# A change to a kernel

A Trainium2 kernel in Tile for eight cores. Each change is traced through the code before it is run; then its result is given, and at the end why.

## The inputs

From the reference program:

~~~python
kernel_name = 'mk_seq_postln_d1_jaxref_r4_c802eb'
_drawn_inputs = setup_float32
def setup_float32(seed: int=0):
    np.random.seed(seed)
    _w = jnp.asarray
    def _L0_attn_setup():
        import jax, jax.numpy as jnp
        import numpy as np
        import math
        D_MODEL = 512
        NUM_HEADS = 16
        HEAD_DIM = D_MODEL // NUM_HEADS
        key = jax.random.key(0)
        k_x, k_wqkv, k_bqkv, k_wo, k_bo = jax.random.split(key, 5)
        B, S = (2, 512)
        scale = 1.0 / math.sqrt(D_MODEL)
        return {'x': jax.random.normal(k_x, (B, S, D_MODEL), dtype=jnp.float32), 'w_qkv': jax.random.normal(k_wqkv, (3 * D_MODEL, D_MODEL), dtype=jnp.float32) * scale, 'b_qkv': jax.random.normal(k_bqkv, (3 * D_MODEL,), dtype=jnp.float32) * 0.01, 'w_out': jax.random.normal(k_wo, (D_MODEL, D_MODEL), dtype=jnp.float32) * scale, 'b_out': jax.random.normal(k_bo, (D_MODEL,), dtype=jnp.float32) * 0.01}
    _L0_attn_in = _L0_attn_setup()
    def _L0_ffn_setup():
        import jax, jax.numpy as jnp
        import numpy as np
        @jax.custom_vjp
        def ste_sign(x):
            return jnp.sign(x)
        def _ste_fwd(x):
            return (jnp.sign(x), None)
        def _ste_bwd(_, g):
            return (g,)
        ste_sign.defvjp(_ste_fwd, _ste_bwd)
        D_MODEL = 512
        D_HIDDEN = 2048
        key = jax.random.key(0)
        k_x, k_up, k_dn = jax.random.split(key, 3)
        x = jax.random.normal(k_x, (2, 512, D_MODEL), dtype=jnp.float32)
        up_weight = jax.random.normal(k_up, (D_HIDDEN, D_MODEL), dtype=jnp.float32) * 0.02
        down_weight = jax.random.normal(k_dn, (D_MODEL, D_HIDDEN), dtype=jnp.float32) * 0.02
        up_scale = jnp.ones((D_HIDDEN,), dtype=jnp.float32)
        down_scale = jnp.ones((D_MODEL,), dtype=jnp.float32)
        output_scale = jnp.ones((1,), dtype=jnp.float32)
        return {'x': x, 'up_weight': up_weight, 'down_weight': down_weight, 'up_scale': up_scale, 'down_scale': down_scale, 'output_scale': output_scale}
    _L0_ffn_in = _L0_ffn_setup()
    _d = {'L0_attn_x': _L0_attn_in['x'], 'L0_attn_w_qkv': _L0_attn_in['w_qkv'], 'L0_attn_b_qkv': _L0_attn_in['b_qkv'], 'L0_attn_w_out': _L0_attn_in['w_out'], 'L0_attn_b_out': _L0_attn_in['b_out'], 'L0_ffn_up_weight': _L0_ffn_in['up_weight'], 'L0_ffn_down_weight': _L0_ffn_in['down_weight'], 'L0_ffn_up_scale': _L0_ffn_in['up_scale'], 'L0_ffn_down_scale': _L0_ffn_in['down_scale'], 'L0_ffn_output_scale': _L0_ffn_in['output_scale']}
    _x0 = _d['L0_attn_x']
    _d['L0_attn_x'] = jax.random.normal(jax.random.fold_in(jax.random.key(0), 1), (2, 1024, 512), dtype=_x0.dtype)
    del _x0
    return _d
def setup_float32(seed=0):
    import zlib
    import numpy as np
    out = dict(_drawn_inputs(seed))
    spreads = {'L0_ffn_up_scale': (1.0, 0.2), 'L0_ffn_down_scale': (1.0, 0.2)}
    factors = {'L0_attn_b_qkv': 6.112, 'L0_attn_b_out': 6.961}
    for name, (base, spread) in spreads.items():
        noise = np.random.default_rng([zlib.crc32(name.encode()), seed]).standard_normal(out[name].shape)
        drawn = base * np.exp(spread * noise) if base else spread * noise
        out[name] = jnp.asarray(drawn.astype(out[name].dtype))
    for name, factor in factors.items():
        out[name] = (out[name] * factor).astype(out[name].dtype)
    return out
def setup_inputs():
    return {k: jnp.asarray(v).astype(jnp.bfloat16) for k, v in setup_float32(0).items()}
~~~

## The kernel

This version passes the check below.

~~~python
import math
import concourse.bass as bass
import concourse.tile as tile
from concourse import mybir
from concourse.libnrt import (
    PhysicalAddress,
    get_dma_mask_from_physical,
    logical_to_physical_core_id,
)
F32 = mybir.dt.float32
BF16 = mybir.dt.bfloat16
ACT = mybir.ActivationFunctionType
ALU = mybir.AluOpType
ENG = mybir.EngineType
T = 1024
HD = 32
EPS = 1e-5
DN0, WSZ = 2048, 4096
NORM2 = 60.0 * math.sqrt(HD)
def input_shard_spec():
    four = ("core_b", "hbm")
    return {
        "L0_attn_x": ("core_a", None, None),
        "L0_attn_w_out": (None, four),
        "L0_ffn_up_weight": (four, None),
        "L0_ffn_down_weight": (None, four),
        "L0_ffn_up_scale": (four,),
    }
def _phys(arm, rank):
    lg = arm.logical - arm.logical % 8 + rank
    return logical_to_physical_core_id(lg, arm.node_id_4, trn_type="TRN2")
def _transfers(arm, jobs):
    me = _phys(arm, arm.logical % 8)
    b = arm.logical % 8 // 4 * 4
    places = {_phys(arm, b + i) for i in range(4)}
    taken, out = 0, []
    for e, moves, per, sem in jobs:
        pd = me ^ e
        assert pd in places
        free = get_dma_mask_from_physical(me, pd) & ~taken
        mine = [i for i in range(16) if free >> i & 1][:per]
        assert len(mine) == per
        mask = sum(1 << i for i in mine)
        taken |= mask
        pa = PhysicalAddress.from_phys(pd)
        pieces = [
            ([src], [bass.Dst(dst, rid=pa.rid, pnc=pa.pnc, write_sem=sem)]) for src, dst in moves
        ]
        if len(pieces) == 1:
            (srcs, (dst,)) = pieces[0]
            out.append(bass.RemoteDMATransfer(dma_engine_mask=mask, src=srcs[0], dst=dst))
        else:
            out.append(bass.RemoteDMATransfer(dma_engine_mask=mask, pieces=pieces))
    return out
def _to_root(arm, src, dst, per, sem):
    me, pd = _phys(arm, arm.logical % 8), _phys(arm, 0)
    free = get_dma_mask_from_physical(me, pd)
    mask = sum(1 << i for i in [i for i in range(16) if free >> i & 1][:per])
    pa = PhysicalAddress.from_phys(pd)
    return [
        bass.RemoteDMATransfer(
            dma_engine_mask=mask, src=src,
            dst=bass.Dst(dst, rid=pa.rid, pnc=pa.pnc, write_sem=sem),
        )
    ]
def kernel(tc, ins, outs):
    nc = tc.nc
    x = ins["L0_attn_x"]
    wqkv = ins["L0_attn_w_qkv"]
    bqkv = ins["L0_attn_b_qkv"]
    wo = ins["L0_attn_w_out"]
    bo = ins["L0_attn_b_out"]
    up = ins["L0_ffn_up_weight"]
    dn = ins["L0_ffn_down_weight"]
    ups = ins["L0_ffn_up_scale"]
    dns = ins["L0_ffn_down_scale"]
    osc = ins["L0_ffn_output_scale"]
    out = outs[0]
    POOL = [ENG.Pool]
    scale = 1.0 / math.sqrt(HD)
    with (
        tc.sbuf_pool(name="const", bufs=1) as cp,
        tc.sbuf_pool(name="work", bufs=2) as wp,
        tc.psum_pool(name="pss", bufs=2) as pS,
        tc.psum_pool(name="pso", bufs=1) as pO,
        tc.psum_pool(name="pst", bufs=2) as pT,
        tc.manual_schedule(engines={ENG.PE, ENG.Activation, ENG.DVE, ENG.Pool, ENG.SP}),
    ):
        nc.scalar.preload_act_table_set("natural_log_exp_and_others")
        xn = cp.tile([128, 8, 512], BF16, name="xn")
        xv = x[0].rearrange("(t p) d -> p t d", p=128)
        wn = cp.tile([128, 3, 512], BF16, name="wn")
        upn = cp.tile([128, 4, 512], BF16, name="upn")
        dnn = cp.tile([128, 4, 512], BF16, name="dnn")
        won = cp.tile([128, 4, 128], BF16, name="won")
        bqk = cp.tile([128, 2], BF16, name="bqk")
        bv = cp.tile([128, 128], BF16, name="bv")
        bot = cp.tile([128, 512], BF16, name="bot")
        ost = cp.tile([128, 1], BF16, name="ost")
        xr = cp.tile([128, 2, 512], BF16, name="xr")
        usb = cp.tile([128, 512], BF16, name="usb")
        dsb = cp.tile([128, 512], BF16, name="dsb")
        pid = nc.sync.partition_id()
        g = pid % 4
        nc.scalar.dma_start(out=xn[:, 0:2, :], in_=xv[:, 0:2, :])
        nc.scalar.dma_start(out=xn[:, 2:4, :], in_=xv[:, 2:4, :])
        nc.sync.dma_start(
            out=wn[:], in_=wqkv[:].rearrange("(i e) d -> e i d", i=3)[bass.ds(g * 128, 128)]
        )
        with nc.allow_non_contiguous_dma(reason="small vectors"):
            nc.sync.dma_start(
                out=bqk[:], in_=bqkv[:].rearrange("(i p) -> p i", i=3)[bass.ds(g * 128, 128), 0:2]
            )
        nc.sync.dma_start(
            out=bv[:], in_=bqkv[bass.ds(g * 128 + 1024, 128)].unsqueeze(0).to_broadcast([128, 128])
        )
        nc.sync.dma_start(out=usb[:], in_=ups[:].unsqueeze(0).to_broadcast([128, 512]))
        nc.sync.dma_start(out=dsb[:], in_=dns[:].unsqueeze(0).to_broadcast([128, 512]))
        nc.sync.dma_start(out=xn[:, 4:8, :], in_=xv[:, 4:8, :])
        nc.sync.dma_start(
            out=xr[:], in_=x[0].rearrange("(c q) d -> q c d", c=2)[bass.ds(g * 128, 128)]
        )
        nc.sync.dma_start(out=bot[:], in_=bo[:].unsqueeze(0).to_broadcast([128, 512]))
        nc.sync.dma_start(out=ost[:], in_=osc[:].unsqueeze(0).to_broadcast([128, 1]))
        wrm = cp.tile([128, 512], BF16, name="wrm")
        nc.vector.memset(wrm[:], 0.0)
        ident = cp.tile([128, 128], BF16, name="ident")
        nc.vector.memset(ident[:], 1.0)
        nc.gpsimd.affine_select(
            out=ident[:], in_=ident[:], compare_op=ALU.is_equal, fill=0.0, base=0,
            pattern=[[-1, 128]], channel_multiplier=1,
        )
        cmask = cp.tile([128, 128], BF16, name="cmask")
        nc.vector.memset(cmask[:], 1.0)
        nc.gpsimd.affine_select(
            out=cmask[:], in_=cmask[:], compare_op=ALU.is_ge, fill=0.0, base=0,
            pattern=[[1, 128]], channel_multiplier=-1,
        )
        nc.gpsimd.dma_start(out=upn[:], in_=up[:].rearrange("(i p) d -> p i d", p=128))
        nc.gpsimd.dma_start(out=won[:], in_=wo[:].rearrange("(i p) d -> p i d", p=128))
        nc.gpsimd.dma_start(out=dnn[:], in_=dn[:].rearrange("(i p) h -> p i h", p=128))
        ones = cp.tile([128, 32], BF16, name="ones")
        nc.vector.memset(ones[:], 1.0)
        allones = cp.tile([128, 128], BF16, name="allones")
        nc.gpsimd.memset(allones[:], 1.0)
        nmask = cp.tile([128, 2, 128], BF16, name="nmask")
        nc.gpsimd.memset(nmask[:], 0.0)
        for i, sgn_ in enumerate((1, -1)):
            nc.gpsimd.affine_select(
                out=nmask[:, i, :], in_=nmask[:, i, :], compare_op=ALU.is_ge, fill=-1e30, base=0,
                pattern=[[-sgn_, 128]], channel_multiplier=sgn_,
            )
        fine = [cp.tile([128, 1], BF16, name=f"fine{c}") for c in range(2)]
        hsel = cp.tile([128, 2], F32, name="hsel")
        nc.vector.memset(hsel[:], 0.0)
        for j in range(4):
            nc.vector.memset(hsel[32 * j : 32 * j + 32, j % 2 : j % 2 + 1], 1.0)
        blk = cp.tile([128, 2, 32], BF16, name="blk")
        nc.gpsimd.memset(blk[:], 0.0)
        for i in range(2):
            for j in range(4):
                nc.gpsimd.memset(blk[32 * j : 32 * j + 32, i, 4 * i + j : 4 * i + j + 1], 1.0)
        sq = [cp.tile([128, 2, 512], BF16, name=f"sq{c}") for c in range(2)]
        unsafe = [cp.tile([1, 1], mybir.dt.int32, name=f"unsafe{c}") for c in range(2)]
        epst = cp.tile([128, 1], F32, name="epst")
        nc.vector.memset(epst[:], EPS)
        Wo = cp.tile([128, 512], BF16, name="Wo")
        Wor = cp.tile([128, 3, 512], BF16, name="Wor")
        Wm = cp.tile([128, WSZ], BF16, name="Wm")
        Wr = cp.tile([128, 3, WSZ], BF16, name="Wr")
        OTr = [cp.tile([128, 4, 128], BF16, name=f"OTr{c}") for c in range(2)]
        Fin = [[cp.tile([128, 4, 512], BF16, name=f"Fin{c}{b}") for b in range(2)] for c in range(2)]
        for c in range(2):
            for b in range(2):
                nc.vector.memset(Fin[c][b][:].bitcast(F32), 0.0)
        def W(s, lo, hi):
            return Wm[:, lo:hi] if s == 0 else Wr[:, s - 1, lo:hi]
        def WO(s):
            return Wo[:] if s == 0 else Wor[:, s - 1]
        pw = pS.tile([128, 2, 512], F32, name="pw", tag="S")
        for i in range(8):
            nc.tensor.matmul(pw[:, i % 2, :], lhsT=wrm[:, 0:128], rhs=wrm[:], start=True, stop=True)
        with tc.collective(
            replica_groups=[list(range(8))],
            shared_outs=[Wor[:], Wr[:], OTr[0][:], OTr[1][:], *[Fin[c][b][:] for c in range(2) for b in range(2)]],
            sems=12,
        ) as cc:
            s_a1, s_a2, s_a3, s_b1, s_b2, s_b3, *rest = cc.sems
            s_o, s_f = rest[0:2], [rest[2:4], rest[4:6]]
            xT = cp.tile([128, 4, T], BF16, name="xT")
            wT = cp.tile([128, 4, 384], BF16, name="wT")
            QT = cp.tile([128, T], BF16, name="QT")
            KT = [cp.tile([128, T], BF16, name=f"KT{i}") for i in range(2)]
            V = cp.tile([128, 8, 128], BF16, name="V")
            bqkf = cp.tile([128, 2], F32, name="bqkf")
            Kf = cp.tile([128, T], BF16, name="Kf")
            ostf = cp.tile([128, 1], F32, name="ostf")
            xrf = cp.tile([128, 2, 512], F32, name="xrf")
            def x_transpose(c, pool, tag, engines):
                for h in range(2):
                    p = pool.tile([128, 4, 256], BF16, name="pxt", tag=tag)
                    for t in range(2):
                        for k in range(4):
                            nc.tensor.transpose(
                                p[:, k, t * 128 : t * 128 + 128],
                                xn[:, c * 4 + h * 2 + t, k * 128 : k * 128 + 128],
                                ident[:],
                            )
                    lo = c * 512 + h * 256
                    engines[h](out=xT[:, :, lo : lo + 256], in_=p[:])
                    yield
            def run(gen):
                for _ in gen:
                    pass
            def w_transpose(i, eng):
                p = pT.tile([128, 4, 128], BF16, name="pwt", tag="t")
                for k in range(4):
                    nc.tensor.transpose(p[:, k, :], wn[:, i, k * 128 : k * 128 + 128], ident[:])
                eng(out=wT[:, :, i * 128 : i * 128 + 128], in_=p[:])
            def qk_proj(i, c):
                sl = slice(c * 512, c * 512 + 512)
                p = pT.tile([128, 512], F32, name="pqk", tag="t")
                for k in range(4):
                    nc.tensor.matmul(
                        p[:], lhsT=wT[:, k, i * 128 : i * 128 + 128], rhs=xT[:, k, sl],
                        start=k == 0, stop=k == 3,
                    )
                    if k == 1:
                        yield
                if i == 0:
                    nc.vector.tensor_scalar(
                        out=QT[:, sl], in0=p[:], scalar1=bqkf[:, 0:1], scalar2=None, op0=ALU.add
                    )
                else:
                    nc.vector.tensor_scalar(
                        out=Kf[:, sl], in0=p[:], scalar1=bqkf[:, 1:2], scalar2=None, op0=ALU.add
                    )
                    for h in range(2):
                        nc.vector.tensor_scalar(
                            out=KT[h][:, sl], in0=Kf[:, sl], scalar1=hsel[:, h : h + 1], scalar2=None,
                            op0=ALU.mult,
                        )
                yield
            def v_proj(c):
                p = pT.tile([128, 4, 128], F32, name="pv", tag="t")
                for t in range(4):
                    for k in range(4):
                        nc.tensor.matmul(
                            p[:, t, :], lhsT=xT[:, k, c * 512 + t * 128 : c * 512 + t * 128 + 128],
                            rhs=wT[:, k, 256:384], start=k == 0, stop=k == 3,
                        )
                    if t == 1:
                        yield
                nc.vector.tensor_tensor(
                    out=V[:, c * 4 : c * 4 + 4, :], in0=p[:],
                    in1=bv[:].unsqueeze(1).to_broadcast([128, 4, 128]), op=ALU.add,
                )
                yield
            vcopy, acopy = nc.vector.tensor_copy, nc.scalar.copy
            run(x_transpose(0, pS, "S", (vcopy, acopy)))
            w_transpose(0, vcopy)
            w_transpose(1, acopy)
            w_transpose(2, vcopy)
            nc.vector.tensor_copy(out=bqkf[:], in_=bqk[:])
            sgn = [cp.tile([128, 4, 512], BF16, name=f"sgn{i}") for i in range(2)]
            def sign(i):
                nc.scalar.activation(out=sgn[i][:], in_=(upn, dnn)[i][:], func=ACT.Sign)
            sign(0)
            run(qk_proj(0, 0))
            run(qk_proj(1, 0))
            run(v_proj(0))
            def wo_prep():
                p = pT.tile([128, 4, 128], BF16, name="pwo", tag="t")
                for i in range(4):
                    nc.tensor.transpose(p[:, i, :], won[:, i, :], ident[:])
                nc.vector.tensor_copy(out=Wo[:], in_=p[:].rearrange("p a b -> p (a b)"))
                yield
            def sign_prep(w):
                scl = (usb, dsb)[w]
                for k in range(4):
                    p = pT.tile([128, 4, 128], BF16, name="pup", tag="t")
                    for i in range(4):
                        nc.tensor.transpose(p[:, i, :], sgn[w][:, i, k * 128 : k * 128 + 128], ident[:])
                    nc.vector.tensor_tensor(
                        out=Wm[:, w * DN0 + k * 512 : w * DN0 + k * 512 + 512],
                        in0=p[:].rearrange("p a b -> p (a b)"), in1=scl[:], op=ALU.mult,
                    )
                    yield
            def w_direct(s1, s2, src, dst):
                for arm in tc.SwitchCoreId(POOL):
                    cc.remote_dma_fused(
                        _transfers(
                            arm,
                            [
                                (e, [(a, d[:, e - 1]) for a, d in zip(src, dst)], n, s.sem)
                                for e, s, n in ((2, s2, 10), (1, s1, 6))
                            ],
                        )
                    )
            def w_forward(s3, src):
                for arm in tc.SwitchCoreId(POOL):
                    cc.remote_dma_fused(
                        _transfers(arm, [(1, [(a[:, 1], a[:, 2]) for a in src], 16, s3.sem)])
                    )
            OTs = [cp.tile([128, 512], BF16, name=f"OTs{c}") for c in range(2)]
            steps = [(0, kb) for kb in range(4)] + [(1, kb) for kb in range(8)]
            def squares(i, c):
                src = (QT, Kf)[i][:, c * 512 : c * 512 + 512]
                nc.gpsimd.tensor_tensor(out=sq[c][:, i, :], in0=src, in1=src, op=ALU.mult)
            def bound(c):
                pn = pT.tile([128, 128], F32, name="pn", tag="t")
                for i in range(2):
                    for j in range(4):
                        nc.tensor.matmul(
                            pn[32 * j : 32 * j + 32, :], lhsT=blk[:, i, :],
                            rhs=sq[c][:, i, j * 128 : j * 128 + 128], start=i == 0, stop=i == 1,
                            tile_position=(0, 32 * j),
                        )
                mx = wp.tile([128, 1], F32, name="mx")
                nc.vector.reduce_max(out=mx[:], in_=pn[:], axis=mybir.AxisListType.X)
                nc.vector.tensor_scalar(
                    out=fine[c][:], in0=mx[:], scalar1=NORM2, scalar2=None, op0=ALU.is_le
                )
            def flag(c):
                pc = pT.tile([1, 1], F32, name="pc", tag="t")
                for i in range(c + 1):
                    nc.tensor.matmul(
                        pc[:], lhsT=fine[i][:], rhs=ones[:, 0:1], start=i == 0, stop=i == c
                    )
                nc.vector.tensor_scalar(
                    out=unsafe[c][:], in0=pc[:], scalar1=128.0 * (c + 1) - 0.5, scalar2=None,
                    op0=ALU.is_lt,
                )
                return nc.values_load(
                    unsafe[c][:], engines=[ENG.PE, ENG.Activation, ENG.DVE], min_val=0, max_val=1
                )
            def guarded(c, po, pz):
                nk = (c + 1) * 512
                mrow = wp.tile([128, 4, 4], F32, name="mrow")
                for t in range(4):
                    hi = c * 512 + t * 128 + 128
                    q = c * 512 + t * 128
                    for j in range(4):
                        pr, jj = j % 2, j // 2
                        s = pS.tile([128, 2, 512], F32, name="s", tag="S")
                        row = s[:].rearrange("p a b -> p (a b)")
                        for lo in range(0, hi, 512):
                            top = min(lo + 512, hi)
                            nc.tensor.matmul(
                                row[:, lo:top], lhsT=QT[64 * jj : 64 * jj + 64, q : q + 128],
                                rhs=KT[pr][64 * jj : 64 * jj + 64, lo:top],
                                start=True, stop=top < hi,
                            )
                        nc.tensor.matmul(
                            row[:, q:hi], lhsT=ident[:], rhs=nmask[:, 0, :], start=False, stop=True
                        )
                        nc.vector.reduce_max(
                            out=mrow[:, t, j : j + 1], in_=row[:, 0:hi], axis=mybir.AxisListType.X
                        )
                dg = wp.tile([128, 4, 512], BF16, name="dg", bufs=1)
                for t in range(4):
                    for j in range(4):
                        nc.vector.tensor_scalar(
                            out=dg[:, j, t * 128 : t * 128 + 128], in0=ident[:],
                            scalar1=mrow[:, t, j : j + 1], scalar2=-1.0, op0=ALU.mult, op1=ALU.mult,
                        )
                for kb in range(4 * c + 4):
                    off = max(0, kb - 4 * c) * 128
                    w = 512 - off
                    pt = wp.tile([128, 4, 512], BF16, name="pt", bufs=5)
                    for pr in range(2):
                        s = pS.tile([128, 2, 512], F32, name="s", tag="S")
                        for jj in range(2):
                            j = jj * 2 + pr
                            nc.tensor.matmul(
                                s[:, jj, :w],
                                lhsT=KT[pr][64 * jj : 64 * jj + 64, kb * 128 : kb * 128 + 128],
                                rhs=QT[64 * jj : 64 * jj + 64, c * 512 + off : c * 512 + 512],
                                start=True, stop=False,
                            )
                            nc.tensor.matmul(
                                s[:, jj, :w], lhsT=allones[:], rhs=dg[:, j, off:],
                                start=False, stop=kb < 4 * c,
                            )
                            if kb >= 4 * c:
                                nc.tensor.matmul(
                                    s[:, jj, :128], lhsT=ident[:], rhs=nmask[:, 1, :],
                                    start=False, stop=True,
                                )
                        nc.scalar.activation(
                            out=pt[:, pr * 2 : pr * 2 + 2, :w], in_=s[:, :, :w], func=ACT.Exp,
                            scale=scale,
                        )
                    pv(c, kb, pt, po, pz)
            def scores(c, kb, pt, pr):
                off = max(0, kb - 4 * c) * 128
                w = 512 - off
                s = pS.tile([128, 2, 512], F32, name="s", tag="S")
                for jj in range(2):
                    nc.tensor.matmul(
                        s[:, jj, :w], lhsT=KT[pr][64 * jj : 64 * jj + 64, kb * 128 : kb * 128 + 128],
                        rhs=QT[64 * jj : 64 * jj + 64, c * 512 + off : c * 512 + 512],
                        start=True, stop=True,
                    )
                nc.scalar.activation(
                    out=pt[:, pr * 2 : pr * 2 + 2, :w], in_=s[:, :, :w], func=ACT.Exp, scale=scale
                )
            def mask(c, kb, pt):
                if kb >= 4 * c:
                    nc.vector.tensor_tensor(
                        out=pt[:, :, :128], in0=pt[:, :, :128],
                        in1=cmask[:].unsqueeze(1).to_broadcast([128, 4, 128]), op=ALU.mult,
                    )
            def pv(c, kb, pt, po, pz):
                off = max(0, kb - 4 * c) * 128
                w = 512 - off
                last = kb == 4 * c + 3
                for dst, lhs in ((po, None), (pz, ones[:])):
                    for j in range(4):
                        nc.tensor.matmul(
                            dst[32 * j : 32 * j + 32, off:],
                            lhsT=V[:, kb, 32 * j : 32 * j + 32] if lhs is None else lhs,
                            rhs=pt[:, (j % 2) * 2 + j // 2, :w], start=kb == 0, stop=last,
                            tile_position=(0, 32 * j),
                        )
            def normalise(c, po, pz):
                lz = wp.tile([128, 512], F32, name="lz")
                rz = wp.tile([128, 512], F32, name="rz")
                nc.scalar.activation(out=lz[:], in_=pz[:], func=ACT.Ln)
                nc.scalar.activation(out=rz[:], in_=lz[:], func=ACT.Exp, scale=-1.0)
                def finish():
                    nc.vector.tensor_tensor(
                        out=OTs[c][:], in0=po[:], in1=rz[:], op=ALU.mult
                    )
                return finish
            def exchange(c):
                for arm in tc.SwitchCoreId(POOL):
                    b = arm.logical % 8 // 4 * 4
                    me = _phys(arm, arm.logical % 8)
                    rank = {_phys(arm, b + i): i for i in range(4)}
                    cc.remote_dma_fused(
                        _transfers(
                            arm,
                            [
                                (e, [(OTs[c][:, d * 128 : d * 128 + 128], OTr[c][:, e, :])], n, s_o[c].sem)
                                for e, n in ((2, 6), (3, 6), (1, 2), (0, 2))
                                for d in [rank[me ^ e]]
                            ],
                        )
                    )
                cc.wait_inc(s_o[c], 16, acquire=[OTr[c][:]])
            def attention():
                n = len(steps)
                pts, acc, unsafe_c = {}, {}, {}
                for i in range(2):
                    squares(i, 0)
                def pv_step(i):
                    c, kb = steps[i]
                    if kb == 0:
                        acc[c] = (
                            pO.tile([128, 512], F32, name="po", tag="o"),
                            pO.tile([128, 512], F32, name="pz", tag="z"),
                        )
                    pv(c, kb, pts.pop(i), *acc[c])
                pvs = {1: [0], 3: [1, 2], 4: [3], 6: [4, 5], 8: [6, 7], 10: [8, 9]}
                for i in range(n):
                    c, kb = steps[i]
                    pts[i] = wp.tile([128, 4, 512], BF16, name="pt", bufs=5)
                    scores(c, kb, pts[i], 0)
                    scores(c, kb, pts[i], 1)
                    if i == 2:
                        sign(1)
                    for k in pvs.get(i, ()):
                        pv_step(k)
                    if i == 1:
                        bound(0)
                    if i == 3:
                        unsafe_c[0] = flag(0)
                    if i == 4:
                        with tc.If(unsafe_c[0] == 1, preferred_fallthrough_block=False):
                            guarded(0, *acc[0])
                    fin = normalise(0, *acc[0]) if i == 4 else None
                    if i == 8:
                        bound(1)
                    if i == 10:
                        unsafe_c[1] = flag(1)
                    yield i
                    mask(c, kb, pts[i])
                    if fin:
                        fin()
                        exchange(0)
                        w_forward_a()
                pv_step(n - 2)
                pv_step(n - 1)
                with tc.If(unsafe_c[1] == 1, preferred_fallthrough_block=False):
                    guarded(1, *acc[1])
                normalise(1, *acc[1])()
                exchange(1)
            def rstd(mv):
                rs = wp.tile([128, 1], F32, name="rs")
                nc.scalar.activation(out=rs[:], in_=mv[:, 1:2], func=ACT.Ln, bias=epst[:])
                nc.scalar.activation(out=rs[:], in_=rs[:], func=ACT.Exp, scale=-0.5)
                return rs
            def norm(o, y, mv, rs):
                nc.vector.tensor_scalar(
                    out=o, in0=y, scalar1=mv[:, 0:1], scalar2=rs[:], op0=ALU.subtract, op1=ALU.mult
                )
            def tail(c):
                nh = 2 if c else 1
                wd = 512 // nh
                cols = [slice(i * wd, i * wd + wd) for i in range(nh)]
                st = wp.tile([128, nh, 6], F32, name=f"st{c}")
                mv = wp.tile([128, 2], F32, name=f"mv{c}")
                y = wp.tile([128, 512], F32, name=f"y{c}")
                for i, cl in enumerate(cols):
                    if c:
                        pp = pO.tile([128, wd], F32, name="pp", tag="oz"[i])
                    else:
                        pp = pT.tile([128, wd], F32, name="pp", tag="t")
                    for k in range(4):
                        nc.tensor.matmul(
                            pp[:], lhsT=OTr[c][:, k, :], rhs=WO(k)[:, cl], start=k == 0, stop=k == 3
                        )
                    nc.vector.tensor_tensor(out=y[:, cl], in0=pp[:], in1=xrf[:, c, cl], op=ALU.add)
                    nc.vector.bn_stats(out=st[:, i, :], in_=y[:, cl])
                nc.vector.bn_aggr(out=mv[:], in_=st[:])
                yield "pp"
                rs = rstd(mv)
                x1b = wp.tile([128, 512], BF16, name="x1b")
                norm(x1b[:], y[:], mv, rs)
                yield "ln"
                pt = pT.tile([128, 4, 128], BF16, name="px1", tag="t")
                for k in range(4):
                    nc.tensor.transpose(pt[:, k, :], x1b[:, k * 128 : k * 128 + 128], ident[:])
                x1T = wp.tile([128, 4, 128], BF16, name="x1T")
                nc.vector.tensor_copy(out=x1T[:], in_=pt[:])
                x1 = wp.tile([128, 512], F32, name="x1")
                norm(x1[:], y[:], mv, rs)
                yield "x1"
                hT = wp.tile([128, 16, 128], BF16, name="hT")
                for s in range(4):
                    if c == 0:
                        ph = pT.tile([128, 4, 128], F32, name="ph", tag="t")
                    elif s < 2:
                        ph = pS.tile([128, 2, 4, 128], F32, name="ph", tag="S")[:, 0]
                    else:
                        ph = pO.tile([128, 4, 128], F32, name="ph", tag="oz"[s % 2])
                    for i in range(4):
                        for k in range(4):
                            o = k * 512 + i * 128
                            nc.tensor.matmul(
                                ph[:, i, :], lhsT=W(s, o, o + 128), rhs=x1T[:, k, :],
                                start=k == 0, stop=k == 3,
                            )
                        if i == 3:
                            if s % 2 and c == 1:
                                nc.scalar.activation(
                                    out=hT[:, s * 4 : s * 4 + 4, :], in_=ph[:, :, :], func=ACT.Relu
                                )
                            else:
                                nc.vector.tensor_scalar_max(
                                    out=hT[:, s * 4 : s * 4 + 4, :], in0=ph[:, :, :], scalar1=0.0
                                )
                        if i % 2:
                            yield "up"
                z = wp.tile([128, 512], F32, name="z")
                st = wp.tile([128, nh, 6], F32, name=f"st{c}")
                mv = wp.tile([128, 2], F32, name=f"mv{c}")
                for i, cl in enumerate(cols):
                    pf = pT.tile([128, wd], F32, name="pf", tag="t")
                    for h in range(16):
                        o = DN0 + (h % 4) * 512
                        nc.tensor.matmul(
                            pf[:], lhsT=hT[:, h, :], rhs=W(h // 4, o + cl.start, o + cl.stop),
                            start=h == 0, stop=h == 15,
                        )
                        if h % 2:
                            yield "dn"
                    nc.vector.scalar_tensor_tensor(
                        out=z[:, cl], in0=pf[:], scalar=ostf[:], in1=x1[:, cl], op0=ALU.mult, op1=ALU.add
                    )
                    nc.vector.bn_stats(out=st[:, i, :], in_=z[:, cl])
                nc.vector.bn_aggr(out=mv[:], in_=st[:])
                yield "z"
                rs = rstd(mv)
                fo = wp.tile([128, 512], BF16, name="fo")
                norm(fo[:], z[:], mv, rs)
                for arm in tc.SwitchCoreId(POOL):
                    r = arm.logical % 8
                    b = r // 4
                    cc.remote_dma_fused(
                        _to_root(arm, fo[:], Fin[c][b][:, r % 4, :], 8, s_f[c][b].sem)
                    )
                    if r == 0:
                        for b in range(2):
                            cc.wait_inc(s_f[c][b], 32, acquire=[Fin[c][b][:]])
                ov = out.rearrange("b (c q p) d -> c p b q d", c=2, q=4, p=128)
                for b in range(2):
                    nc.sync.dma_start(out=ov[c, :, b], in_=Fin[c][b][:])
                yield "out"
            def fillers():
                yield from sign_prep(0)
                yield from wo_prep()
                w_direct(s_a1, s_a2, (Wo[:], Wm[:, 0:DN0]), (Wor, Wr[:, :, 0:DN0]))
                yield from x_transpose(1, pT, "t", (vcopy, vcopy))
                yield from qk_proj(0, 1)
                yield from sign_prep(1)
                yield from qk_proj(1, 1)
                yield from v_proj(1)
                nc.vector.tensor_copy(out=ostf[:], in_=ost[:])
                yield "end"
            def w_forward_a():
                cc.wait_inc(s_a2, 10, acquire=[Wor[:, 1], Wr[:, 1, 0:DN0]])
                w_forward(s_a3, (Wor, Wr[:, :, 0:DN0]))
                cc.wait_inc(s_a1, 6, acquire=[Wor[:, 0], Wr[:, 0, 0:DN0]])
                cc.wait_inc(s_a3, 16, acquire=[Wor[:, 2], Wr[:, 2, 0:DN0]])
            def w_b():
                w_direct(s_b1, s_b2, (Wm[:, DN0:],), (Wr[:, :, DN0:],))
                cc.wait_inc(s_b2, 10, acquire=[Wr[:, 1, DN0:]])
                w_forward(s_b3, (Wr[:, :, DN0:],))
                cc.wait_inc(s_b1, 6, acquire=[Wr[:, 0, DN0:]])
                cc.wait_inc(s_b3, 16, acquire=[Wr[:, 2, DN0:]])
            for c in range(2):
                nc.gpsimd.tensor_tensor(out=xrf[:, c, :], in0=xr[:, c, :], in1=bot[:], op=ALU.add)
            fill = fillers()
            def pop(gen, n=1):
                for _ in range(n):
                    next(gen, None)
            t0, t1 = tail(0), tail(1)
            plan = {0: 3, 1: 2, 2: 2, 3: 2, 4: 1, 5: 4, 6: 1, 7: 3}
            for i in attention():
                if i in plan:
                    pop(fill, plan[i])
                if i == 7:
                    for k in range(2):
                        squares(k, 1)
                    w_b()
                if i >= 8:
                    pop(t0, {8: 1, 9: 1, 10: 1, 11: 3}[i])
            pop(t0, 5)
            pop(t1)
            pop(t0, 4)
            pop(t1)
            pop(t0, 3)
            pop(t1)
            for _ in range(8):
                pop(t1)
            pop(t0)
            pop(t1, 4)
            pop(t0)
            for _ in t0:
                pass
            for _ in t1:
                pass
~~~

## The check

Each version is built for the chip and then run in the instruction-level simulator with its race detector on. The run must end, and the outputs must be finite and agree with the reference within bounds. A version can fail by a data race, a semaphore race, a deadlock, NaN or inf, wrong values, a read of memory that it has not written, or a refusal by the build. The simulator fills memory that was never written with NaN and refuses most reads of bytes that still belong to an earlier tile. Tile gives a tile its slot at its first write; tiles of one tag take their slots in the order in which the code first writes them, while other ready work may be reordered; a deadlock over slots is found when the kernel is built. The race detector takes semaphore waits and drains, with what follows from them, as order. Queue order serves between TensorE's matmuls and transposes, except in the row-tile case below; on another engine it does not order a compute instruction's write after an earlier compute instruction's read, whatever the distance. It also counts as data races, when nothing orders them, two engines on one PSUM bank and 32-partition quadrant, reads included; two matmuls from different row tiles of one tiling mode into one bank and quadrant; and two Pool instructions in which different Q7 cores both read or both write the same 16 partitions, the cores being counted from each operand's start partition. A wait on an engine's compute instruction covers its earlier compute instructions. Most reads of SBUF or PSUM bytes last written under another tensor's name are refused, padding included.

## Change 1, to the kernel above

~~~diff
--- before.py
+++ after.py
@@ -16,7 +16,7 @@
 HD = 32
 EPS = 1e-5
 DN0, WSZ = 2048, 4096
-NORM2 = 60.0 * math.sqrt(HD)
+ZMAX = math.exp(40.0)
 def input_shard_spec():
     four = ("core_b", "hbm")
     return {
@@ -131,7 +131,7 @@
             pattern=[[-1, 128]], channel_multiplier=1,
         )
         cmask = cp.tile([128, 128], BF16, name="cmask")
-        nc.vector.memset(cmask[:], 1.0)
+        nc.vector.memset(cmask[:], 3e38)
         nc.gpsimd.affine_select(
             out=cmask[:], in_=cmask[:], compare_op=ALU.is_ge, fill=0.0, base=0,
             pattern=[[1, 128]], channel_multiplier=-1,
@@ -155,12 +155,6 @@
         nc.vector.memset(hsel[:], 0.0)
         for j in range(4):
             nc.vector.memset(hsel[32 * j : 32 * j + 32, j % 2 : j % 2 + 1], 1.0)
-        blk = cp.tile([128, 2, 32], BF16, name="blk")
-        nc.gpsimd.memset(blk[:], 0.0)
-        for i in range(2):
-            for j in range(4):
-                nc.gpsimd.memset(blk[32 * j : 32 * j + 32, i, 4 * i + j : 4 * i + j + 1], 1.0)
-        sq = [cp.tile([128, 2, 512], BF16, name=f"sq{c}") for c in range(2)]
         unsafe = [cp.tile([1, 1], mybir.dt.int32, name=f"unsafe{c}") for c in range(2)]
         epst = cp.tile([128, 1], F32, name="epst")
         nc.vector.memset(epst[:], EPS)
@@ -304,38 +298,30 @@
                     )
             OTs = [cp.tile([128, 512], BF16, name=f"OTs{c}") for c in range(2)]
             steps = [(0, kb) for kb in range(4)] + [(1, kb) for kb in range(8)]
-            def squares(i, c):
-                src = (QT, Kf)[i][:, c * 512 : c * 512 + 512]
-                nc.gpsimd.tensor_tensor(out=sq[c][:, i, :], in0=src, in1=src, op=ALU.mult)
-            def bound(c):
-                pn = pT.tile([128, 128], F32, name="pn", tag="t")
-                for i in range(2):
-                    for j in range(4):
-                        nc.tensor.matmul(
-                            pn[32 * j : 32 * j + 32, :], lhsT=blk[:, i, :],
-                            rhs=sq[c][:, i, j * 128 : j * 128 + 128], start=i == 0, stop=i == 1,
-                            tile_position=(0, 32 * j),
-                        )
-                mx = wp.tile([128, 1], F32, name="mx")
-                nc.vector.reduce_max(out=mx[:], in_=pn[:], axis=mybir.AxisListType.X)
+            def check(c, pz, rz):
+                both = wp.tile([128, 512], F32, name="both")
+                tot = wp.tile([128, 1], F32, name="tot")
+                nc.vector.scalar_tensor_tensor(
+                    out=both[:], in0=pz[:], scalar=1.0, in1=rz[:], op0=ALU.mult, op1=ALU.add,
+                    accum_out=tot[:],
+                )
                 nc.vector.tensor_scalar(
-                    out=fine[c][:], in0=mx[:], scalar1=NORM2, scalar2=None, op0=ALU.is_le
+                    out=fine[c][:], in0=tot[:], scalar1=ZMAX, scalar2=None, op0=ALU.is_le
                 )
             def flag(c):
                 pc = pT.tile([1, 1], F32, name="pc", tag="t")
-                for i in range(c + 1):
-                    nc.tensor.matmul(
-                        pc[:], lhsT=fine[i][:], rhs=ones[:, 0:1], start=i == 0, stop=i == c
-                    )
+                nc.tensor.matmul(pc[:], lhsT=fine[c][:], rhs=ones[:, 0:1], start=True, stop=True)
                 nc.vector.tensor_scalar(
-                    out=unsafe[c][:], in0=pc[:], scalar1=128.0 * (c + 1) - 0.5, scalar2=None,
-                    op0=ALU.is_lt,
+                    out=unsafe[c][:], in0=pc[:], scalar1=127.5, scalar2=None, op0=ALU.is_lt
                 )
+            def load_flag(c):
                 return nc.values_load(
-                    unsafe[c][:], engines=[ENG.PE, ENG.Activation, ENG.DVE], min_val=0, max_val=1
+                    unsafe[c][:], engines=[ENG.PE, ENG.Activation, ENG.DVE],
+                    skip_runtime_bounds_check_because="a comparison's result, only branched on",
                 )
-            def guarded(c, po, pz):
-                nk = (c + 1) * 512
+            def guarded(c):
+                po = pO.tile([128, 512], F32, name="po", tag="o")
+                pz = pO.tile([128, 512], F32, name="pz", tag="z")
                 mrow = wp.tile([128, 4, 4], F32, name="mrow")
                 for t in range(4):
                     hi = c * 512 + t * 128 + 128
@@ -367,7 +353,7 @@
                 for kb in range(4 * c + 4):
                     off = max(0, kb - 4 * c) * 128
                     w = 512 - off
-                    pt = wp.tile([128, 4, 512], BF16, name="pt", bufs=5)
+                    pt = wp.tile([128, 4, 512], BF16, name="gpt", bufs=2)
                     for pr in range(2):
                         s = pS.tile([128, 2, 512], F32, name="s", tag="S")
                         for jj in range(2):
@@ -392,6 +378,8 @@
                             scale=scale,
                         )
                     pv(c, kb, pt, po, pz)
+                rz = inverse(pz)
+                scaled(c, po, rz)
             def scores(c, kb, pt, pr):
                 off = max(0, kb - 4 * c) * 128
                 w = 512 - off
@@ -409,7 +397,7 @@
                 if kb >= 4 * c:
                     nc.vector.tensor_tensor(
                         out=pt[:, :, :128], in0=pt[:, :, :128],
-                        in1=cmask[:].unsqueeze(1).to_broadcast([128, 4, 128]), op=ALU.mult,
+                        in1=cmask[:].unsqueeze(1).to_broadcast([128, 4, 128]), op=ALU.min,
                     )
             def pv(c, kb, pt, po, pz):
                 off = max(0, kb - 4 * c) * 128
@@ -423,16 +411,14 @@
                             rhs=pt[:, (j % 2) * 2 + j // 2, :w], start=kb == 0, stop=last,
                             tile_position=(0, 32 * j),
                         )
-            def normalise(c, po, pz):
+            def inverse(pz):
                 lz = wp.tile([128, 512], F32, name="lz")
                 rz = wp.tile([128, 512], F32, name="rz")
                 nc.scalar.activation(out=lz[:], in_=pz[:], func=ACT.Ln)
                 nc.scalar.activation(out=rz[:], in_=lz[:], func=ACT.Exp, scale=-1.0)
-                def finish():
-                    nc.vector.tensor_tensor(
-                        out=OTs[c][:], in0=po[:], in1=rz[:], op=ALU.mult
-                    )
-                return finish
+                return rz
+            def scaled(c, po, rz):
+                nc.vector.tensor_tensor(out=OTs[c][:], in0=po[:], in1=rz[:], op=ALU.mult)
             def exchange(c):
                 for arm in tc.SwitchCoreId(POOL):
                     b = arm.logical % 8 // 4 * 4
@@ -451,9 +437,7 @@
                 cc.wait_inc(s_o[c], 16, acquire=[OTr[c][:]])
             def attention():
                 n = len(steps)
-                pts, acc, unsafe_c = {}, {}, {}
-                for i in range(2):
-                    squares(i, 0)
+                pts, acc = {}, {}
                 def pv_step(i):
                     c, kb = steps[i]
                     if kb == 0:
@@ -468,33 +452,32 @@
                     pts[i] = wp.tile([128, 4, 512], BF16, name="pt", bufs=5)
                     scores(c, kb, pts[i], 0)
                     scores(c, kb, pts[i], 1)
-                    if i == 2:
+                    if i == 3:
                         sign(1)
+                    if i == 5:
+                        flag(0)
+                    if i == 6:
+                        with tc.If(load_flag(0) == 1, preferred_fallthrough_block=False):
+                            guarded(0)
                     for k in pvs.get(i, ()):
                         pv_step(k)
-                    if i == 1:
-                        bound(0)
-                    if i == 3:
-                        unsafe_c[0] = flag(0)
-                    if i == 4:
-                        with tc.If(unsafe_c[0] == 1, preferred_fallthrough_block=False):
-                            guarded(0, *acc[0])
-                    fin = normalise(0, *acc[0]) if i == 4 else None
-                    if i == 8:
-                        bound(1)
-                    if i == 10:
-                        unsafe_c[1] = flag(1)
+                    rz = inverse(acc[0][1]) if i == 4 else None
                     yield i
                     mask(c, kb, pts[i])
-                    if fin:
-                        fin()
+                    if rz:
+                        scaled(0, acc[0][0], rz)
+                        check(0, acc[0][1], rz)
+                    if i == 6:
                         exchange(0)
                         w_forward_a()
                 pv_step(n - 2)
                 pv_step(n - 1)
-                with tc.If(unsafe_c[1] == 1, preferred_fallthrough_block=False):
-                    guarded(1, *acc[1])
-                normalise(1, *acc[1])()
+                rz = inverse(acc[1][1])
+                scaled(1, acc[1][0], rz)
+                check(1, acc[1][1], rz)
+                flag(1)
+                with tc.If(load_flag(1) == 1, preferred_fallthrough_block=False):
+                    guarded(1)
                 exchange(1)
             def rstd(mv):
                 rs = wp.tile([128, 1], F32, name="rs")
@@ -632,8 +615,6 @@
                 if i in plan:
                     pop(fill, plan[i])
                 if i == 7:
-                    for k in range(2):
-                        squares(k, 1)
                     w_b()
                 if i >= 8:
                     pop(t0, {8: 1, 9: 1, 10: 1, 11: 3}[i])
~~~

### Trace

1. Hunks in order.
 - `NORM2` becomes `ZMAX = math.exp(40.0)`.
 - `cmask` is filled with 3e38.
 - `blk` and `sq` go.
 - `squares` and `bound` give way to `check`, with new work tiles `both` [128,512] F32 and `tot` [128,1] F32. `flag` uses one matmul, and `load_flag` holds the `values_load`.
 - `guarded(c)` takes its own `po`/`pz` under tags o and z, uses `gpt` (bufs=2), and ends with `inverse` and `scaled`.
 - `mask` uses `ALU.min`.
 - `normalise` splits into `inverse` and `scaled`.
 - In `attention`, `sign(1)` moves to i=3, `flag(0)` to i=5, the first `If` to i=6, and `exchange(0)` with `w_forward_a()` after yield 6. The second flag comes at the end.
 - The `squares(k, 1)` calls in the main loop go.

2. Mask values. 3e38 is below the bf16 maximum of about 3.39e38, so the memset is finite. `affine_select` puts 0.0 above the diagonal. `pt` comes from Exp and is at least 0, so `min(pt, 3e38)` keeps it and `min(pt, 0)` gives 0. For ordinary values this equals the multiplication by 1 or 0. Dtypes and shapes are unchanged.

3. Space: `gpt` adds 8192 bytes and `both` 4096, while `sq` frees 4096. Is there room?
 - Const, large inputs: xn 8192, wn 3072, upn and dnn 8192, won 1024, xr 2048, and bv, bot, usb, dsb, wrm 4352.
 - Const, weights and exchange: Wo 1024, Wor 3072, Wm 8192, Wr 24576, OTr 2048, Fin 16384, sgn 8192, OTs 2048.
 - Const, projections: xT 8192, wT 3072, QT 2048, KT 4096, V 2048, Kf 2048, xrf 4096. With masks and small tiles the pool comes to about 119,700.
 - Work: pt 20480, dg 4096, gpt 8192, lz, rz and both 12288, y0 and y1 8192, x1b and x1T 4096, x1 4096, hT 8192, z 4096, fo 2048, small tiles about 600: about 76,400.
 - The total is about 196,000 bytes. The Trainium skill's SBUF page gives about 208 KiB usable, which is 212,992. It fits with about 16 KiB spare.

4. `check` operands. `in0=pz[:]` is in PSUM and `in1=rz[:]` in SBUF. The Trainium skill's PSUM page allows a VectorE instruction one PSUM tensor input, and there is one. Every operand starts at partition 0, so the quadrants match. `both` and `tot` are F32 in SBUF. Whether the builder takes `accum_out=` on `scalar_tensor_tensor` is not shown by any printed line; the Trainium skill does describe VectorE ops with an accumulator output, without naming this one.

5. Does the flag stay 0 on these inputs? x is unit normal and the weights are scaled by 1/sqrt(512), so scaled scores are near unit size. `pz` runs from a few hundredths (row 0, one key) to a few thousand. A sum over 512 columns of `pz + 1/pz` stays near 1e6 or below, against e^40 = 2.35e17. So `fine` is 1 on all 128 partitions, the matmul gives 128, and `128 < 127.5` is false: `unsafe` is 0. All of `pz` is written, since kb=0 covers all 512 columns and the four j cover 128 partitions. The guarded branch is built but not entered.

6. Tags o and z hold one slot each.
 - `acc[0]` is first written at i=1 by `pv_step(0)`. Its last PE write is `pv_step(3)` at i=4. `inverse` then reads pz on ScalarE, and after the yield `scaled` reads po and `check` reads pz.
 - At i=6 the `If` precedes `for k in pvs.get(i, ())`, so guarded(0)'s po and pz come next, and `acc[1]` from `pv_step(4)` after them.
 - No read of `acc[0]` follows the `If`: the i=4 block is its last reader.
 - At the end, `scaled(1)`, `check(1)` and `flag(1)` precede `guarded(1)`, and tail(1)'s `pp` under "oz" is written after `exchange(1)`. The order closes without a cycle.

7. Can two engines meet on the pz bank? ScalarE's Ln reads it and VectorE's `check` reads it. `check` needs `rz`, which Exp makes from `lz`, which Ln makes, so the data dependence orders the two reads. PE writes the bank again only after the slot is released. The po bank has VectorE alone as reader. No conflict.

8. pT, two slots.
 - `flag(0)` at i=5: ten fill pops precede it (3+2+2+2+1). The tenth ends with sign_prep(1)'s first block already copied out, so no half-filled tile is held.
 - At i=6 the half-done `pqk` of qk_proj(1,1) (fourteenth pop) is open across the `If`, but guarded touches only pS and pO.
 - `flag(1)`: t0 has had 1+1+1+3 = 6 pops: pp, ln, x1 and three "up". `ph` for s=0 has been read by its Relu; `ph` for s=1 is half filled. `pc` takes the other slot. The s=1 tile is finished later without needing `pc`'s slot. No deadlock.

9. Waits around the flag. `flag(0)` on PE needs `fine[0]`, from VectorE after i=4's `check`, which needs ScalarE's Exp behind step 4's score exps. Those need only PE work already issued. At i=6 PE, ScalarE and VectorE load `unsafe[0]`, written by VectorE at i=5. Nothing there waits on a later instruction. The same chain at the end, `scaled`, `check`, `flag`, load, is linear.

10. Moved fillers. `sign(1)` at i=3 precedes sign_prep(1)'s first transposes at the i=4 pop. `w_direct` for a is issued at the sixth pop, i=2, before `w_forward_a` at i=6. `w_b` at i=7 follows, with Wm's upper half complete at the i=5 pops. Every core issues the same Pool order, so the 10, 6, 16 and 16 increments keep their senders. `OTr[0]` is acquired at i=6, before tail(0)'s first pop at i=8.

11. OTs is now written by `scaled` and, conditionally, inside the `If` on VectorE, then read by Pool's remote DMA. `exchange(0)` follows the `If` in code, so Tile's dependency covers both writers. An engine outside a conditional already follows writes acquired inside one: `nc.sync` reads `Fin` after the Pool-only switch with `cc.wait_inc`. How an untaken branch settles its semaphores belongs to the builder.

12. Removed names: `squares`, `bound`, `blk` and `sq` have no remaining use. `Kf` still feeds KT. `gpt` has its own name, so live `pts` 4, 5 and 6 are not rotated out. lz and rz have two slots; the i=4 `rz` is finished with before guarded(0)'s. `if rz:` relies on a tile object being true, as an ordinary Python object is.

13. Weighing. No fault was found. The riskiest new access is the reuse of the one-slot o and z tags by `guarded`; it closes because the `If` at i=6 stands before `for k in pvs.get(i, ())` and after `check(0, acc[0][1], rz)`. What stays open are builder arguments (`accum_out`, the bounds-check keyword). The forecast is a pass.

Verdict before the run: it passes the check (chance of passing: 80 in 100).

### Result

The version passed the check.

## Why change 1 passed

A near version deadlocked:

~~~text
concourse.bass_interp.DeadlockException: Deadlock detected!
Tile pt_1086 (needed by I-1001, BassTileConditionalBlock from kernel.py::460) is waiting for a slot of tag 'pt' (without tag= or offset=, a tile's tag is its name) of pool 'work' (bufs=5); only 3 of that tag's slots are held (by pt_922, pt_954, pt_987), but this control-flow block can't start until as many are free as its body uses.
If the tiles on a line above must be live at the same time, raise bufs= for their tag or give some of them another tag.
Core 0, ins I-1193, InstMatmult from kernel.py::408 deadlocked waiting for instruction I-1001, BassTileConditionalBlock from kernel.py::460 to start in instruction I-1193
[cut]
~~~

From that version to this one:

~~~diff
--- before.py
+++ after.py
@@ -354,5 +354,5 @@
                     off = max(0, kb - 4 * c) * 128
                     w = 512 - off
-                    pt = wp.tile([128, 4, 512], BF16, name="pt", bufs=5)
+                    pt = wp.tile([128, 4, 512], BF16, name="gpt", bufs=2)
                     for pr in range(2):
                         s = pS.tile([128, 2, 512], F32, name="s", tag="S")
~~~

The place most likely to break is the first `If`, moved to i = 6, where it stands before `for k in pvs.get(i, ())`. By then `pts[4]`, `pts[5]` and `pts[6]` are written, and their readers, `pv_step(4)` and later, come after the block.

In the near version `guarded(0)` also took its probability tiles from tag `pt`, four of them for `kb` 0 to 3. Of the five slots three are held and two free. The message states the deciding rule: the block "can't start until as many are free as its body uses". The slots are freed by matmuls such as I-1193, which waits for I-1001 to start. The cycle closes while building. I-1001 is the i = 6 block and I-1193 a matmul of `pv`: counted from the hunk headers of change 1, `with tc.If(load_flag(0) == 1` stands at line 460 and that matmul at line 408, and the near version differs only by one line replaced in place. For the three held tiles the message prints only ids; the order of the code makes them `pts[4]` to `pts[6]`.

The line `name="gpt", bufs=2` gives the body its own tag, with none of its slots held at entry. The four body tiles then take turns in two slots.

The older kernel shared `pt` safely. Its `If` at i = 4 came after `pv_step(3)`, so only `pts[4]` was held and four slots were free. The end block comes after every `pv_step`.

On a chip. No chip run of this version is shown, and a pass in the simulator leaves that open.

The trace in hindsight. The forecast was right. Step 12 came nearest: `gpt` has its own name and `pts` 4, 5 and 6 are live. It named the wrong danger, though: sharing `pt` would have stopped the block from starting, with two slots free for four tiles. Step 13 therefore ranked the reuse of tags o and z as riskiest and missed the `pt` count. Recounted, one statement is false: step 2 puts the 0.0 of `cmask` above the diagonal. With `pattern=[[1, 128]]`, `channel_multiplier=-1` and `is_ge`, the fill goes where the column is smaller than the partition, which is below the tile's diagonal; keys lie on the partitions, so the step's conclusion stands. Step 4 left the builder's view of `accum_out` open, step 13 the bounds-check keyword, and step 11 how an untaken branch settles its semaphores. The pass settles all three for this build and simulator; the guarded branch itself was, by step 5, not run.

To carry over. When a conditional block is moved ahead of the readers of live tiles, count for each tag its body uses the slots held at entry against those the body needs. A tag of the body's own removes that dependence.
